# A change to a kernel

A Trainium2 kernel in raw Bass. Each change is traced through the code before it is run; then its result is given, and at the end why.

## The inputs

From the reference program:

~~~python
kernel_name = 'mk_vit_tower_cls_d4_tok_img1024_r4_e944b1'
~~~

The reference program's inputs, by name, type and shape:

~~~text
x: float32 [8, 256, 256, 1]
cls_tok: float32 [1, 1, 256]
L0_tok_Wa: float32 [1024, 1]
L0_tok_ba: float32 [1]
L0_tok_Wd1: float32 [3072, 3]
L0_tok_bd1: float32 [3]
L0_tok_Wd2: float32 [12288, 3]
L0_tok_bd2: float32 [3]
L0_tok_Wd3: float32 [49152, 3]
L0_tok_bd3: float32 [3]
L0_attn_Wk: float32 [64, 256]
L0_attn_Wv: float32 [64, 256]
L0_attn_Wq: float32 [64, 256]
L0_attn_Wg: float32 [1, 256]
L0_attn_bg: float32 [1]
L0_attn_Wo: float32 [256, 64]
L0_ffn_norm_scale: float32 [256]
L0_ffn_w_router: float32 [8, 256]
L0_ffn_w_up: float32 [8, 1024, 256]
L0_ffn_w_down: float32 [8, 256, 512]
L1_attn_Wq_down: float32 [256, 1024]
L1_attn_Wk_down: float32 [256, 1024]
L1_attn_Wv_down: float32 [256, 1024]
L1_attn_Wq_up_c: float32 [64, 8]
L1_attn_Wq_up_e: float32 [64, 8]
L1_attn_Wk_up_c: float32 [64, 8]
L1_attn_Wk_up_e: float32 [64, 8]
L1_attn_Wv_up: float32 [64, 16]
L1_attn_Wc: float32 [256, 256]
L1_ffn_w_router: float32 [16, 256]
L1_ffn_gate_up_proj: float32 [16, 256, 1024]
L1_ffn_down_proj: float32 [16, 512, 256]
L1_ffn_w_gate: float32 [512, 256]
L1_ffn_w_up: float32 [512, 256]
L1_ffn_w_down: float32 [256, 512]
L2_attn_Win_f: float32 [1024, 256]
L2_attn_convw_f: float32 [512, 4]
L2_attn_convb_f: float32 [512]
L2_attn_Wx_f: float32 [80, 512]
L2_attn_Wdt_f: float32 [512, 16]
L2_attn_bdt_f: float32 [512]
L2_attn_Alog_f: float32 [512, 32]
L2_attn_Dp_f: float32 [512]
L2_attn_Wout_f: float32 [256, 512]
L2_attn_ln_g_f: float32 [256]
L2_attn_ln_b_f: float32 [256]
L2_attn_Win_b: float32 [1024, 256]
L2_attn_convw_b: float32 [512, 4]
L2_attn_convb_b: float32 [512]
L2_attn_Wx_b: float32 [80, 512]
L2_attn_Wdt_b: float32 [512, 16]
L2_attn_bdt_b: float32 [512]
L2_attn_Alog_b: float32 [512, 32]
L2_attn_Dp_b: float32 [512]
L2_attn_Wout_b: float32 [256, 512]
L2_attn_ln_g_b: float32 [256]
L2_attn_ln_b_b: float32 [256]
L2_attn_Wfuse: float32 [256, 512]
L2_attn_bfuse: float32 [256]
L2_ffn_gate_w: float32 [8, 256]
L2_ffn_down_w: float32 [8, 64, 256]
L2_ffn_down_b: float32 [8, 64]
L2_ffn_up_w: float32 [8, 256, 64]
L2_ffn_up_b: float32 [8, 256]
L3_attn_W_Q: float32 [256, 256]
L3_attn_W_K: float32 [256, 256]
L3_attn_W_V: float32 [256, 256]
L3_attn_W_K_prime: float32 [256, 256]
L3_attn_W_O: float32 [256, 256]
L3_attn_alpha: float32 []
L3_ffn_router_w: float32 [32, 256]
L3_ffn_router_b: float32 [32]
L3_ffn_weights1: float32 [32, 256, 64]
L3_ffn_bias1: float32 [32, 64]
L3_ffn_weights2: float32 [32, 64, 256]
L3_ffn_bias2: float32 [32, 256]
~~~

## The kernel

This version passes the check below. Parts that the changes do not touch are left out, as marked.

~~~python
from contextlib import ExitStack
import numpy as np
import concourse.bass as bass
from concourse import mybir
F32 = mybir.dt.float32
BF16 = mybir.dt.bfloat16
U32 = mybir.dt.uint32
ALU = mybir.AluOpType
ACT = mybir.ActivationFunctionType
AX = mybir.AxisListType.X
P = 128
B = 8
# ... lines 13 to 15 left out
T = IMG + 1
# ... lines 17 to 19 left out
class Turn:
    def __init__(self, i, per, credit=0):
        self.i, self.per, self.credit = i, per, credit
    def __call__(self, n):
        return self.i * self.per + (n + self.credit)
def signal(nc, ctx, name):
    return ctx.enter_context(nc.semaphore(name))
# ... lines 27 to 39 left out
def settle(eng, k):
    eng.sem_inc(k.passed, 1)
# ... lines 42 to 69 left out
def section_tokens(nc, k, img, wa, wd, tok_b):
    rows = [IMG >> l for l in range(4)]
    cols = [8 >> l for l in range(4)]
    BB = 2
    G = 32
    with ExitStack() as ctx:
        sb = lambda name, shape: ctx.enter_context(nc.sbuf_tensor("tok_" + name, shape, F32))
# ... lines 77 to 97 left out
        with nc.Block() as block:
# ... lines 99 to 122 left out
            def _(dve):
# ... lines 124 to 133 left out
                for l in (1, 2, 3):
                    R, N = cols[l], rows[l]
                    L, Hh = lo[:, :, 0:R, 0:2 * N], hi[:, :, 0:R, 0:2 * N]
                    nc.vector.tensor_tensor(L, src[:, :, 0::2, :], src[:, :, 1::2, :], ALU.add)
                    link(nc.vector.tensor_tensor(Hh, src[:, :, 0::2, :], src[:, :, 1::2, :], ALU.subtract))
                    for bb in range(BB):
# ... lines 140 to 144 left out
                        last = nc.vector.tensor_tensor(det[l][:, bb, 2], H0, H1, ALU.subtract)
# ... lines 146 to 181 left out
                for bb in range(BB):
                    nc.vector.tensor_scalar_mul(low[3][:, bb], low[3][:, bb], ex[:, 18 + bb:19 + bb])
                    for j, l in enumerate((3, 2, 1)):
                        for s in range(3):
                            at = j * 6 + bb * 3 + s
                            last = nc.vector.tensor_scalar_mul(det[l][:, bb, s], det[l][:, bb, s], ex[:, at:at + 1])
                link(last)
                for l in (3, 2, 1):
                    R, N = cols[l], rows[l]
                    for bb in range(BB):
# ... lines 192 to 196 left out
                        last = nc.vector.tensor_tensor(H1, det[l][:, bb, 1], det[l][:, bb, 2], ALU.subtract)
                    link(last)
                    dst = low[l - 1] if l > 1 else pix
                    for bb in range(BB):
                        L, Hh = lo[:, bb, 0:R, 0:2 * N], hi[:, bb, 0:R, 0:2 * N]
                        nc.vector.tensor_tensor(dst[:, bb, 0::2, :], L, Hh, ALU.add)
                        last = nc.vector.tensor_tensor(dst[:, bb, 1::2, :], L, Hh, ALU.subtract)
# ... lines 204 to 209 left out
def layer_norm(nc, k, block, after=None):
    sq, rstd, ps = [k.ln_sq, k.ln_cen], k.ln_rstd, k.ln_ps
# ... lines 212 to 271 left out
def section_memory(nc, k, wqv, wk, wg, bg, wo):
# ... lines 273 to 276 left out
    with ExitStack() as ctx:
        sb = lambda name, shape: ctx.enter_context(nc.sbuf_tensor("mem_" + name, shape, F32))
        ps = lambda name, shape: ctx.enter_context(nc.psum_tensor("mem_" + name, shape, F32))
# ... lines 280 to 289 left out
        p_s, p_r = ps("ps", [P, BANK]), ps("pr", [P, BANK])
# ... lines 291 to 295 left out
        with nc.Block() as block:
# ... lines 297 to 382 left out
            def _(act):
# ... lines 384 to 406 left out
                nc.scalar.activation(gate[:], p_z[0:B, 0:T], ACT.Exp, bias=nbg[0:B, :], scale=-1.0).then_inc(s["exp_gate"], 1)
# ... lines 408 to 419 left out
            def _(dve):
                link = Link(dve, k.dve_link)
                def columns(i):
                    dve.wait_ge(s["spread"], i + 1)
                    nc.vector.tensor_scalar(dec[:, i % 2, 0:T], p_c[:, 0:T], ccol[:, 0, i:i + 1], 0.0, ALU.subtract, ALU.min)
                    nc.vector.tensor_scalar(dec[:, i % 2, T:S3], p_c[:, P:T], ccol[:, 1, i:i + 1], 0.0, ALU.subtract, ALU.min).then_inc(s["cols"], 1)
# ... lines 426 to 438 left out
                dve.wait_ge(s["w_in"], 16 * 5)
# ... lines 440 to 461 left out
RING, NB, NE = 3, 6, 4
# ... lines 463 to 501 left out
def section_attention(nc, k, tag, causal, scale, con, w_q, w_k, w_v, w_o, fold=None, rope=None, w_k2=None, alpha=None):
# ... lines 503 to 506 left out
    with ExitStack() as ctx:
        sb = lambda name, shape, dt=F32: ctx.enter_context(nc.sbuf_tensor(tag + "_" + name, shape, dt))
        ps = lambda name, shape: ctx.enter_context(nc.psum_tensor(tag + "_" + name, shape, F32))
# ... lines 510 to 524 left out
        maskb, eyeb = sb("maskb", [P, 2, 3 * P], BF16), sb("eyeb", [P, P], BF16)
# ... lines 526 to 536 left out
        free = [signal(nc, ctx, tag + "_free%d" % n) for n in range(RING)]
# ... lines 538 to 541 left out
        def read_out(eng, *key):
            eng.wait_ge(free[order[key] % RING], order[key] // RING + 1)
        def bank(*key):
            return ring[:, order[key] % RING]
        def released(ins, *key):
            ins.then_inc(free[order[key] % RING], 1)
# ... lines 548 to 553 left out
        with nc.Block() as block:
            @block.sync
            def _(sp):
                ld = lambda dst, src: sp.dma_start(dst, src).then_inc(s["w_in"], 16)
# ... lines 558 to 576 left out
            def _(pool):
                def last_token(i):
                    pool.wait_ge(k.ln_free, i + 2)
                    if i >= 2:
                        read_out(pool, "v", i - 2)
                    nc.gpsimd.tensor_copy(xl[:, i % 2], k.x[:, :, i, T - 1:T].broadcast_to([P, C, HEADS])).then_inc(s["xl_in"], 1)
                def last_value(i):
# ... lines 584 to 586 left out
                    nc.gpsimd.tensor_tensor(vlb[:, i % 2, :, :, 0:DH], vr[:, i % 2].rearrange("p (g j d) -> p g j d", j=J4, d=DH),
                                            eye16.rearrange("p (g j) -> p g j", j=J4).unsqueeze(3).broadcast_to([HEADS, G, J4, DH]), ALU.mult).then_inc(s["vl_in"], 1)
                def last_columns(u):
# ... lines 590 to 596 left out
                    hs = slice(J4 * g, J4 * g + J4)
# ... lines 598 to 613 left out
            def _(pe):
                taken = [0]
                def take(*key):
# ... lines 617 to 619 left out
                    if n >= RING:
                        pe.wait_ge(free[n % RING], n // RING)
# ... lines 622 to 625 left out
                pe.wait_ge(s["w_in"], 16 * n_in)
# ... lines 627 to 639 left out
                def project(u):
                    i, g = u // G, u % G
                    cols = slice(g * P, g * P + P)
# ... lines 643 to 661 left out
                def scores(u, a, jp):
# ... lines 663 to 670 left out
                    b1, b2 = (u + 1) % NB, u % NB
# ... lines 672 to 758 left out
                def last_out(i):
# ... lines 760 to 808 left out
            def _(act):
# ... lines 810 to 834 left out
                def take_values(u, a):
# ... lines 836 to 839 left out
                    nc.scalar.copy(os_[:, u % 2, a, :], po[:, ua % 2, 0:256]).then_inc(s["os_in"], 1)
# ... lines 841 to 879 left out
            def _(dve):
# ... lines 881 to 890 left out
                dve.wait_ge(s["w_in"], 16 * n_in)
# ... lines 892 to 964 left out
                def last_query_max(i):
                    done(dve, "lq", i)
                    link(nc.vector.tensor_reduce(mlq[:], bank("lq", i)[0:HEADS, 0:A, 0:T], AX, ALU.max))
                    nc.vector.tensor_scalar(nlq[:, i % 2, :], mlq[:], -scale, None, ALU.mult).then_inc(s["nlq_in"], 1)
# ... lines 969 to 1016 left out
                    if 0 <= u + 1 < U:
                        lower_query(u + 1)
        clear(nc, k, [*s.values(), *free])
DI, NS_, RK, KC = 512, 32, 16, 4
DJ = DI // P
NQ_ = 8
QN = NS_ // NQ_
# ... lines 1024 to 1029 stand in the diff
        w_in, w_x = sb("win", [P, C, 2 * DI]), sb("wx", [P, DJ, 2 * NS_ + RK])
        w_dt = sb("wdt", [2 * NS_ + RK, DI])
        w_out, w_fu = sb("wout", [P, DJ, D]), sb("wfu", [P, C, D])
        cols = sb("cols", [P, 2, DJ, KC + 3])
        a_n = sb("an", [P, 2, DJ, NS_])
        lnc = sb("lnc", [P, 2, 3, C])
        eye3 = sb("eye3", [3 * NS_, NS_])
        sel = sb("sel", [3 * NS_, NS_, P], BF16)
        uc2, zs2, dt2, dtu2 = (sb(n, [P, 2, DJ, T]) for n in ("uc", "zs", "dt", "dtu"))
# ... lines 1039 to 1057 stand in the diff
        SUB = 4 * NCH
        def image(u, d):
            return u - B * d
        def units(eng, body):
            body(0, 0, 0, None, 0)
            with eng.Fori(0, B // 2 - 1) as m:
                body(2 * m + 1, 1, 0, 0, 0)
# ... lines 1065 to 1071 left out
        def per_unit(eng, sem, u, per):
            n = [0]
            def link(ins):
                n[0] += 1
                assert n[0] <= per
                ins.then_inc(sem, 1)
                eng.wait_ge(sem, u * per + n[0])
            return link
        with nc.Block() as block:
            @block.sync
            def _(sp):
# ... lines 1083 to 1086 left out
                for dst, src in first:
                    sp.dma_start(dst, src).then_inc(s["w_in"], 16)
                sp.wait_ge(s["proj_done"], 8 * B)
                sp.wait_ge(s["xd_done"], B)
                sp.wait_ge(s["dt_done"], DJ * B)
                for dst, src in ((w_in[:], b["win"]), (w_x[:], b["wx"]), (w_dt[2 * NS_:], b["wdt"])):
                    sp.dma_start(dst, src).then_inc(s["in_back"], 16)
                sp.wait_ge(s["o_done"], B)
                sp.wait_ge(s["f_done"], B)
                for dst, src in ((w_out[:], b["wout"]), (w_fu[:], b["wfu"])):
                    sp.dma_start(dst, src).then_inc(s["out_back"], 16)
            @block.gpsimd
            def _(pool):
                pool.wait_ge(k.ln_free, B + 1)
                pool.sem_inc(s["hc_done"], 4)
                def take(u, d):
                    dst = k.xb[:, :, 0:T] if d == 0 else k.xb[:, :, T - 1::-1]
                    nc.gpsimd.tensor_copy(dst, k.x[:, :, bass.ds(image(u, d), 1), :].rearrange("p c o t -> p c (o t)")).then_inc(s["x_in"], 1)
                def lead(v):
                    nc.gpsimd.memset(e2[:, :, 0:3], 0.0)
                    nc.gpsimd.memset(dt2[:, v, :, 0:2], 0.0)
                    nc.gpsimd.memset(dtu2[:, v, :, 0:1], 0.0).then_inc(s["lead"], 1)
                def taps(u, v, pair):
                    link = per_unit(pool, s["conv_link"], u * 2 + pair, KC - 1)
                    pool.wait_ge(s["proj_free"], Turn(u, 8, 2)(2 * pair + 2))
# ... lines 1112 to 1114 left out
                def cut(u, m):
                    pool.wait_ge(s["part_set"], 2 * u + m + 1)
                    r = slice(0, 2 * NS_)
                    nc.gpsimd.tensor_tensor(rank[r, :], rank[r, :], part[:, m, :], ALU.subtract).then_inc(s["part_cut"], 1)
                def soften(u, v, j):
                    link = per_unit(pool, s["soft_link"], u * DJ + j, 5)
                    if j == 0:
                        pool.wait_ge(s["dt_exp"], u + 1)
                    link(nc.gpsimd.tensor_tensor(e1[:, j, :], e1[:, j, :], dtu2[:, v, j, :], ALU.mult))
                    link(nc.gpsimd.tensor_tensor(e1[:, j, :], e1[:, j, :], e2[:, j, :], ALU.subtract))
                    settle(pool, k)
                    link(nc.gpsimd.tensor_scalar_max(e1[:, j, :], e1[:, j, :], 0.0))
# ... lines 1127 to 1132 stand in the diff
                        j, q = n // QN, n % QN
                        if j == 0:
                            pool.wait_ge(s["c_free"], c_free(NQ_ * (q + 1)))
                        for half in range(2):
                            part_ = slice(4 * half, 4 * half + 4)
# ... lines 1138 to 1150 stand in the diff
                            if n == 3:
                                pool.wait_ge(s["dt_set"], Turn(u, DJ)(DJ))
                                settle(pool, k)
                                lead(1 - v)
                            if n in (5, 6):
                                taps(u + 1, 1 - v, n - 5)
                            if n in (9, 10):
# ... lines 1158 to 1161 left out
                                soften(u + 1, 1 - v, 1)
                take(0, 0)
                lead(0)
                for pair in range(2):
                    taps(0, 0, pair)
                for m in range(2):
                    cut(0, m)
# ... lines 1169 to 1174 stand in the diff
                pe.wait_ge(s["sel_set"], 1)
                pe.wait_ge(s["w_in"], 16 * 13)
                def project(u, n):
                    pe.wait_ge(s["proj_free"], Turn(u, 8, 2)(n - 1))
                    for c in range(C):
                        ins = nc.tensor.matmul(pm[:, n % 2, 0:T], w_in[:, c, n * P:n * P + P], k.xb[:, c, 0:T], start=(c == 0), stop=(c == C - 1))
                    ins.then_inc(s["proj_done"], 1)
                def b_c_rank(u, v):
                    pe.wait_ge(s["proj_free"], Turn(u, 8, 2)(8))
                    pe.wait_ge(s["uc_done"], u + 1)
                    for j in range(DJ):
                        ins = nc.tensor.matmul(pm[0:2 * NS_ + RK, 0, 0:T], w_x[:, j, :], uc2[:, v, j, :], start=(j == 0), stop=(j == DJ - 1))
                    ins.then_inc(s["xd_done"], 1)
                def time_step(u, j):
                    if j == 0:
                        pe.wait_ge(s["xd_out"], u + 1)
                    r = slice(2 * NS_, 2 * NS_ + RK)
                    if j >= 2:
                        pe.wait_ge(s["dt_free"], Turn(u, DJ)(j if j == 3 else 1))
# ... lines 1194 to 1208 stand in the diff
                    if m % 2 == 0:
                        pe.wait_ge(s["hc_done"], Turn(u, 2 * NCH, 4)(2 * n + m // 2 + 1))
                    if m == 0 and q == 0:
# ... lines 1212 to 1223 stand in the diff
                    if m == 3:
                        ins.then_inc(s["o_done"], 1)
                def mean(u):
                    pe.wait_ge(s["o_out"], u + 1)
                    for c in range(C):
                        ins = nc.tensor.matmul(pm[:, 1, 0:T], k.mean[:], k.ln_sq[:, c, :], start=(c == 0), stop=(c == C - 1))
                    ins.then_inc(s["t_done"], 1)
                def variance(u):
                    pe.wait_ge(s["sqd"], u + 1)
                    for c in range(C):
                        ins = nc.tensor.matmul(pm[:, 1, 0:T], k.mean[:], k.ln_sq[:, c, :], start=(c == 0), stop=(c == C - 1))
                    ins.then_inc(s["var"], 1)
                def fuse(u, c):
                    pe.wait_ge(s["normed"], u + 1)
                    for cc in range(C):
                        ins = nc.tensor.matmul(pm[:, c, 0:T], w_fu[:, cc, c * P:c * P + P], k.ln_cen[:, cc, :], start=(cc == 0), stop=(cc == C - 1))
                    if c == 0:
                        ins.then_inc(s["f_done"], 1)
                def body(u, v, d, before, after):
# ... lines 1243 to 1249 stand in the diff
                                spread_b(u, v, 4 * n + m + 2)
                            elif after is not None:
                                spread_b(u + 1, 1 - v, 4 * n + m + 2 - SUB)
                            if n >= 2:
                                total(u, n - 2, m)
                            elif before is not None:
                                total(u - 1, NCH - 2 + n, m)
                            if n < QN:
                                spread_c(u, v, NQ_ * n + 2 * m)
                                spread_c(u, v, NQ_ * n + 2 * m + 1)
                            if after is not None:
                                if (n, m) == (4, 0):
                                    if (after, d) == (1, 0):
                                        pe.wait_ge(s["in_back"], 16 * 3)
                                    pe.wait_ge(s["x_in"], u + 2)
                                    pe.wait_ge(s["c_free"], Turn(u, NS_, 2)(NS_))
                                if n in (4, 5) and m in (0, 2):
                                    project(u + 1, 2 * (n - 4) + m // 2)
                                if (n, m) in ((7, 1), (7, 2)):
                                    if m == 1 and before is not None:
# ... lines 1270 to 1274 left out
                                    b_c_rank(u + 1, 1 - v)
                                if n == 10 and m < 2:
                                    if m == 1 and before is not None:
                                        pe.wait_ge(s["cent"], u)
                                    time_step(u + 1, m)
                                if (n, m) in ((11, 0), (12, 0)):
                                    time_step(u + 1, n - 9)
# ... lines 1282 to 1288 stand in the diff
                                        if after is not None:
                                            pe.wait_ge(s["proj_free"], Turn(u + 1, 8, 2)(DJ))
                                        else:
                                            pe.wait_ge(s["c_free"], Turn(u, NS_, 2)(NS_))
                                    outward(u - 1, 1 - v, m)
                                if (n, m) == (9, 1):
                                    mean(u - 1)
                                if (n, m) == (11, 1):
                                    if after is not None:
                                        pe.wait_ge(s["dt_free"], Turn(u + 1, DJ)(2))
# ... lines 1299 to 1301 left out
                                if (n, m) == (13, 0):
                                    if after is not None:
                                        pe.wait_ge(s["dt_free"], Turn(u + 1, DJ)(DJ))
                                    fuse(u - 1, 0)
                    if (before, d) == (0, 1):
                        pe.wait_ge(s["out_back"], 16 * 2)
                pe.wait_ge(s["x_in"], 1)
                for n in range(8):
                    project(0, n)
# ... lines 1311 to 1317 stand in the diff
                last = UN - 1
                for n in (NCH - 2, NCH - 1):
                    for m in range(4):
                        total(last, n, m)
                pe.wait_ge(s["f_out"], last + 2)
                for m in range(4):
                    outward(last, 1, m)
                mean(last)
                variance(last)
                fuse(last, 1)
                fuse(last, 0)
            @block.scalar
            def _(act):
                ln_scalar(act)
                link = Link(act, k.act_link)
                act.wait_ge(s["w_in"], 16 * 13)
                act.wait_ge(s["rates"], 1)
                link(nc.scalar.activation(a_n[:], a_n[:], ACT.Exp))
                link(nc.scalar.mul(a_n[:], a_n[:], -1.0))
                act.sem_inc(s["proj_free"], 2)
                act.sem_inc(s["c_free"], 2)
                def take_u(u, v, d, n):
                    if n == 0:
                        act.wait_ge(s["lead"], u + 1)
                    act.wait_ge(s["proj_done"], Turn(u, 8)(n + 1))
                    for m, dst in enumerate((e2[:, n, 3:T], dt2[:, v, n, 2:T], dtu2[:, v, n, 1:T])):
                        nc.scalar.activation(dst, pm[:, n % 2, 0:T - (KC - 1 - m)], ACT.Copy, scale=cols[:, d, n, m:m + 1])
                    nc.scalar.activation(e1[:, n, :], pm[:, n % 2, 0:T], ACT.Identity, bias=cols[:, d, n, KC:KC + 1], scale=cols[:, d, n, KC - 1:KC]).then_inc(s["proj_free"], 1)
                def take_z(u, v):
                    for n in range(DJ):
                        act.wait_ge(s["proj_done"], Turn(u, 8)(DJ + n + 1))
                        nc.scalar.activation(zs2[:, v, n, :], pm[:, n % 2, 0:T], ACT.Silu).then_inc(s["proj_free"], 1)
                    act.wait_ge(s["conv_link"], Turn(u, 2 * (KC - 1))(2 * (KC - 1)))
                    nc.scalar.activation(uc2[:, v], e1[:], ACT.Silu).then_inc(s["uc_done"], 1)
                    act.preload_act_table_set("natural_log_exp_and_others")
                def take_rank(u):
                    act.wait_ge(s["xd_done"], u + 1)
                    nc.scalar.copy(rank[:], pm[0:2 * NS_ + RK, 0, 0:T]).then_inc(s["xd_out"], 1)
                    act.wait_ge(s["xd_out"], u + 1)
                    nc.scalar.copy(part[:, 0, :], rank[0:2 * NS_, :]).then_inc(s["part_set"], 1)
                def second(u):
                    act.wait_ge(s["part_cut"], 2 * u + 1)
                    nc.scalar.copy(part[:, 1, :], rank[0:2 * NS_, :]).then_inc(s["part_set"], 1)
                def stack(u, v):
                    act.wait_ge(s["part_cut"], 2 * u + 2)
# ... lines 1363 to 1366 left out
                    ins.then_inc(s["stacked"], 1)
                def take_dt(u, v, d, j):
                    act.wait_ge(s["dt_done"], Turn(u, DJ)(j + 1))
                    src = pm[:, int(j == 1), 0:T]
                    nc.scalar.activation(dt2[:, v, j, :], src, ACT.Relu, bias=cols[:, d, j, KC + 1:KC + 2])
                    nc.scalar.activation(e1[:, j, :], src, ACT.Abs, bias=cols[:, d, j, KC + 1:KC + 2]).then_inc(s["dt_free"], 1)
                def soften(u, v):
                    hlink = per_unit(act, s["act_head"], u, 2)
                    act.wait_ge(s["dt_free"], Turn(u, DJ)(DJ))
# ... lines 1376 to 1379 left out
                def take_out(u):
                    act.wait_ge(s["o_done"], u + 1)
                    nc.scalar.copy(k.ln_sq[:], pm[:, :, 0:T]).then_inc(s["o_out"], 1)
                def square(u):
                    act.wait_ge(s["cent"], u + 1)
                    nc.scalar.activation(k.ln_sq[:], k.ln_cen[:], ACT.Square).then_inc(s["sqd"], 1)
                def root(u):
                    act.wait_ge(s["var"], u + 1)
                    per_unit(act, s["act_tail"], u, 1)(nc.scalar.activation(k.ln_rstd[:], pm[:, 1, 0:T], ACT.Ln, bias=k.eps[:, 0:1]))
                    nc.scalar.activation(pm[:, 1, 0:T], k.ln_rstd[:], ACT.Exp, scale=-0.5).then_inc(s["std"], 1)
                def affine(u, d):
                    act.wait_ge(s["scaled"], u + 1)
                    for c in range(C):
                        ins = nc.scalar.activation(k.ln_cen[:, c, :], k.ln_cen[:, c, :], ACT.Identity, bias=lnc[:, d, 1, c:c + 1], scale=lnc[:, d, 0, c:c + 1])
                    ins.then_inc(s["normed"], 1)
                def decay(u, v, d, n, m, free):
                    j, q = n // QN, n % QN
                    if q == 0 and m == 0:
                        act.wait_ge(s["dt_set"], Turn(u, DJ)(j + 1))
                    if free is not None:
# ... lines 1400 to 1417 stand in the diff
                            take_u(u + 1, 1 - v, after, 3)
                        if n == 7 and before is not None:
                            take_out(u - 1)
                        if n == 10 and before is not None:
                            square(u - 1)
                        if n == 11 and before is not None:
                            root(u - 1)
                        if n == 12 and before is not None:
                            affine(u - 1, before)
                        for m in range(4):
                            free = Turn(u, SUB, 4)(4 * (n - 1) + m + 1) if n or before is not None else None
                            if n + 1 < NCH:
                                decay(u, v, d, n + 1, m, free)
                            elif after is not None:
                                decay(u + 1, 1 - v, after, 0, m, free)
                            if n < QN:
# ... lines 1434 to 1445 stand in the diff
                            if n == 5:
                                take_u(u + 1, 1 - v, after, 1)
                                take_u(u + 1, 1 - v, after, 2)
                            if n == 7:
                                take_z(u + 1, 1 - v)
                            if n == 9:
                                take_rank(u + 1)
                            if n == 10:
                                take_dt(u + 1, 1 - v, after, 0)
                                take_dt(u + 1, 1 - v, after, 1)
                                second(u + 1)
                            if n == 11:
                                take_dt(u + 1, 1 - v, after, 2)
                            if n == 12:
                                take_dt(u + 1, 1 - v, after, 3)
                                soften(u + 1, 1 - v)
# ... lines 1462 to 1468 stand in the diff
                take_rank(0)
                for j in range(DJ):
                    take_dt(0, 0, 0, j)
# ... lines 1472 to 1483 stand in the diff
                affine(last, 1)
            @block.vector
            def _(dve):
# ... lines 1487 to 1492 stand in the diff
                nc.vector.tensor_copy(sel[:], eye3[:].unsqueeze(2).broadcast_to([3 * NS_, NS_, P])).then_inc(s["sel_set"], 1)
                dve.sem_inc(s["b_free"], 4)
                dve.sem_inc(s["y_free"], 2)
                dve.sem_inc(s["ys_done"], 2)
# ... lines 1497 to 1505 stand in the diff
                def scale(u):
                    dve.wait_ge(s["std"], u + 1)
                    nc.vector.tensor_tensor(k.ln_cen[:], k.ln_cen[:], pm[:, 1, 0:T].unsqueeze(1).broadcast_to([P, C, T]), ALU.mult).then_inc(s["scaled"], 1)
                def add(u, d):
                    dve.wait_ge(s["f_done"], u + 1)
                    for c in range(C):
                        hb = k.h[:, c, bass.ds(image(u, d), 1), :].rearrange("p o t -> p (o t)")
                        if d == 0:
                            ins = nc.vector.scalar_tensor_tensor(out=hb, in0=pm[:, c, 0:T], scalar=lnc[:, 0, 2, c:c + 1], in1=hb, op0=ALU.add, op1=ALU.add)
                        else:
                            ins = nc.vector.tensor_tensor(hb, hb, pm[:, c, T - 1::-1], ALU.add)
                    ins.then_inc(s["f_out"], 1)
                def product(u, v, p):
                    j = p // (4 * QN)
                    if p % (4 * QN) == 0:
# ... lines 1521 to 1527 stand in the diff
                        j = n // QN
                        for m in range(4):
                            p = 4 * n + m
                            if p + 1 < SUB:
                                product(u, v, p + 1)
                            elif after is not None:
# ... lines 1534 to 1552 stand in the diff
                                    scale(u - 1)
                                if (n, m) == (13, 2):
                                    add(u - 1, before)
                product(0, 0, 0)
# ... lines 1557 to 1562 stand in the diff
        clear(nc, k, s.values())
def section_adapters(nc, k, w_g, w_d, b_d, w_u, b_u):
    E, BN = 8, 64
    HC = E * BN // P
    with ExitStack() as ctx:
        sb = lambda name, shape, dt=F32: ctx.enter_context(nc.sbuf_tensor("ada_" + name, shape, dt))
        ps = lambda name, shape: ctx.enter_context(nc.psum_tensor("ada_" + name, shape, F32))
# ... lines 1570 to 1574 left out
        st = sb("st", [B, 4])
# ... lines 1576 to 1583 left out
        py = k.ln_ps
        s = {n: signal(nc, ctx, "ada_" + n) for n in "w_in pooled logits sm_in sm_out diag_set spread gates_set h_done h_act h_scaled y_done y_out".split()}
        ln_tensor, ln_scalar, ln_vector = layer_norm(nc, k, None)
        with nc.Block() as block:
            @block.sync
            def _(sp):
                for dst, src in ((wg[:], w_g), (wd[:], w_d), (wu[:], w_u), (bd[:], b_d), (bu[:], b_u), (iota[:], k.iota[0:E].partition_broadcast(P))):
                    sp.dma_start(dst, src).then_inc(s["w_in"], 16)
            @block.tensor
            def _(pe):
                def down(i, half):
                    if i:
                        pe.wait_ge(s["h_act"], 2 * i + half - 1)
# ... lines 1597 to 1610 left out
                pe.wait_ge(s["w_in"], 16 * 6)
# ... lines 1612 to 1625 left out
            def _(act):
                ln_scalar(act)
                act.wait_ge(s["sm_in"], 1)
                nc.scalar.activation(ex[:], lg[:], ACT.Exp).then_inc(s["sm_out"], 1)
                act.wait_ge(s["w_in"], 16 * 6)
# ... lines 1631 to 1640 left out
            def _(dve):
# ... lines 1642 to 1646 left out
                def scale(i):
# ... lines 1648 to 1660 left out
                nc.vector.tensor_scalar(lg[:], pl[0:B, 0:E], st[:, 0:1], None, ALU.subtract).then_inc(s["sm_in"], 1)
                dve.wait_ge(s["w_in"], 16 * 6)
# ... lines 1663 to 1677 left out
                nc.vector.tensor_tensor(diag[:], wt[:].unsqueeze(1).broadcast_to([B, B, E]), k.ident[0:B, 0:B].unsqueeze(2).broadcast_to([B, B, E]), ALU.mult).then_inc(s["diag_set"], 1)
# ... lines 1679 to 1695 left out
NCK = -(-NTOK // P)
# ... lines 1697 to 1699 left out
NCK = -(-NTOK // P)
def chunk_width(m):
    return min(P, NTOK - m * P)
def section_sparse(nc, k, tag, E, top, w_router, w_up, w_down, b_router=None, scale=None, shared=False):
# ... lines 1704 to 1712 left out
    with ExitStack() as ctx:
        sb = lambda name, shape, dt=F32: ctx.enter_context(nc.sbuf_tensor(tag + "_" + name, shape, dt))
        ps = lambda name, shape: ctx.enter_context(nc.psum_tensor(tag + "_" + name, shape, F32))
# ... lines 1716 to 1725 left out
        mx, st, gt = sb("mx", [P, 2, NCK]), sb("st", [P, NCK]), sb("gt", [P, 3, NCK])
# ... lines 1727 to 1776 left out
        with nc.Block() as block:
            @block.sync
            def _(sp):
# ... lines 1780 to 1782 left out
                if rms:
                    sp.dma_start(sc[:], scale).then_inc(s["r_in"], 16)
# ... lines 1785 to 1790 left out
                sp.dma_start(x_dram.rearrange("(r p) d -> p r d", p=P), zero[:].unsqueeze(1).broadcast_to([P, NBLK, D])).then_inc(s["zeroed"], 16)
# ... lines 1792 to 1839 left out
            def _(pe):
                def mean(i):
                    if i >= 2:
                        pe.wait_ge(s["cent"], i - 1)
# ... lines 1844 to 1846 left out
                def variance(i):
                    pe.wait_ge(s["sqd"], i + 1)
# ... lines 1849 to 1852 left out
                    ins.then_inc(s["var"], 1)
                def turn_and_route(i):
                    if i == 0:
                        pe.wait_ge(s["rw_set"], 1)
                    for m in chunks_of[i]:
                        w = chunk_width(m)
                        at = slice(m * P, m * P + w)
                        pe.wait_ge(s["free"], i + 1)
# ... lines 1861 to 1979 left out
            def _(act):
                act.preload_act_table_set("natural_log_exp_and_others")
                def square(i):
                    act.wait_ge(s["cent"], i + 1)
                    if i >= 2:
                        act.wait_ge(s["var"], i - 1)
                    nc.scalar.activation(sq[i % 2][:], k.x[:, :, i, :], ACT.Square).then_inc(s["sqd"], 1)
                def root(i):
                    act.wait_ge(s["var"], i + 1)
                    if i >= 2:
                        act.wait_ge(s["free"], i - 1)
# ... lines 1991 to 1994 left out
                    nc.scalar.activation(rstd[:, i % 2], rstd[:, i % 2], ACT.Exp, scale=-0.5).then_inc(s["std"], 1)
                def take_tokens(i):
                    for m in chunks_of[i]:
                        w = chunk_width(m)
                        act.wait_ge(s["turned"], m + 1)
                        nc.scalar.copy(tok[0:w, m, :], pl[0:w, m % 2, 0:2 * E + D]).then_inc(s["tok_out"], 1)
# ... lines 2001 to 2009 left out
                if glu:
                    act.wait_ge(s["gate_in"], 1)
                    nc.scalar.activation(gt[:, 2, :], gt[:, 2, :], ACT.Exp).then_inc(s["exp_in"], 1)
                if top == "sigmoid1":
                    act.wait_ge(s["gate_set"], 1)
                    act.wait_ge(s["tok_out"], NCK)
                    for m in range(NCK):
                        w = chunk_width(m)
                        nc.scalar.activation(tok[0:w, m, rows], tok[0:w, m, rows], ACT.Copy, scale=gt[0:w, 0, m:m + 1]).then_inc(s["tok_set"], 1)
# ... lines 2019 to 2027 left out
                def take_rows(b):
# ... lines 2029 to 2031 left out
                    nc.scalar.copy(xt[:, b % 2].rearrange("p c t -> p (c t)"), px(b)[:, 0:D]).then_inc(s["xt_in"], 1)
# ... lines 2033 to 2043 left out
                def take_result(b):
# ... lines 2045 to 2047 left out
                    nc.scalar.activation(yo[:, b % YR, :], pl[:, 1, 0:D], ACT.Copy if glu else ACT.Relu).then_inc(s["y_in"], 1)
# ... lines 2049 to 2060 left out
            def _(dve):
# ... lines 2062 to 2082 left out
                def center(i):
                    dve.wait_ge(s["mean"], i + 1)
                    nc.vector.tensor_tensor(k.x[:, :, i, :], k.h[:, :, i, :], pu[:, i % 2, 0, 0:T].unsqueeze(1).broadcast_to([P, C, T]), ALU.subtract).then_inc(s["cent"], 1)
                def normalize(i):
                    dve.wait_ge(s["std"], i + 1)
# ... lines 2088 to 2098 left out
                    ins.then_inc(s["free"], 1)
# ... lines 2100 to 2216 left out
def build(nc, a, out, last):
    with ExitStack() as ctx:
        sb = lambda name, shape, dt=F32: ctx.enter_context(nc.sbuf_tensor(name, shape, dt))
# ... lines 2220 to 2232 left out
        k.ident = sb("ident", [P, P])
# ... lines 2234 to 2236 left out
        k.ln_ps = ctx.enter_context(nc.psum_tensor("ln_ps", [P, 2, BANK], F32))
# ... lines 2238 to 2300 left out
def layouts(i):
# ... lines 2302 to 2351 left out
    a["sel"] = np.tile(np.eye(NS_, dtype=np.float32), (3, 1))
# ... lines 2353 to 2379 left out
~~~

## The check

Each version is built for the chip and then run in the instruction-level simulator with its race detector on. The run must end, and the outputs must be finite and agree with the reference within bounds. A version can fail by a data race, a semaphore race, a deadlock, NaN or inf, wrong values, a read of memory that it has not written, or a refusal by the build. The simulator fills memory that was never written with NaN and refuses most reads of bytes that still belong to an earlier tile.

## Change 1, to the kernel above

~~~diff
--- before.py
+++ after.py
@@ -1024,6 +1024,7 @@
 TU = T + KC - 1
 def section_mamba(nc, k, con, dirs, bfuse):
     UN = 2 * B
+    L = T - 1
     with ExitStack() as ctx:
         sb = lambda name, shape, dt=F32: ctx.enter_context(nc.sbuf_tensor("ssm_" + name, shape, dt))
         ps = lambda name, shape: ctx.enter_context(nc.psum_tensor("ssm_" + name, shape, F32))
@@ -1039,19 +1040,22 @@
         part = sb("part", [2 * NS_, 2, T], BF16)
         bst2, cst2 = sb("bst", [3 * NS_, 2, T], BF16), sb("cst", [3 * NS_, 2, T], BF16)
         rank = sb("rank", [2 * NS_ + RK, T])
-        cb = sb("cb", [P, NS_, T])
+        cb = sb("cb", [P, NS_, L])
         eyeb = sb("eyeb", [3 * NS_, NS_], BF16)
-        b0 = sb("b0", [P, 2, NS_])
-        da = sb("da", [P, 2, NQ_, T - 1])
-        hs = sb("hs", [P, 2, NQ_, T])
-        hc = sb("hc", [P, 2, NQ_, T])
+        da = sb("da", [P, 2, NQ_, L])
+        hs = sb("hs", [P, 2, NQ_, L])
+        hc = sb("hc", [P, 2, NQ_, L])
+        bc_l = sb("bcl", [P, 2, 2, NS_])
+        h_l = sb("hl", [P, 2, DJ, NS_])
+        da_l, t_l = sb("dal", [P, DJ, NS_]), sb("tl", [P, DJ, NS_])
+        y_l = sb("yl", [P, 2, DJ])
         e1, e2 = sb("e1", [P, DJ, T]), sb("e2", [P, DJ, T])
-        pb = ps("pb", [P, 4, 2, T - 1])
+        pb = ps("pb", [P, 4, 2, L])
         py = ps("py", [P, 2, BANK])
         pm = k.ln_ps
-        names = ("w_in sel_set rates in_back out_back x_in proj_done proj_free lead uc_done xd_done xd_out part_set part_cut stacked first_done first_out h_first dt_done "
+        names = ("w_in sel_set rates in_back out_back x_in proj_done proj_free lead uc_done xd_done xd_out part_set part_cut stacked last_bc last_out rate_l decay_l sum_l y_last z_last dt_done "
                  "dt_free dt_exp dt_set c_done c_free b_done b_free da_done b_set hc_done y_free ys_done o_done o_out "
-                 "t_done cent sqd var std scaled normed f_done f_out conv_link soft_link main_link act_head act_tail").split()
+                 "t_done cent sqd var std scaled normed f_done f_out conv_link soft_link last_link main_link act_head act_tail").split()
         s = {n: signal(nc, ctx, "ssm_" + n) for n in names}
         ln_tensor, ln_scalar, ln_vector = layer_norm(nc, k, None)
         NCH = DJ * QN
@@ -1127,6 +1131,17 @@
                     link(nc.gpsimd.tensor_tensor(e1[:, j, :], e1[:, j, :], e2[:, j, :], ALU.add))
                     link(nc.gpsimd.tensor_tensor(dt2[:, v, j, :], dt2[:, v, j, :], e1[:, j, :], ALU.add))
                     nc.gpsimd.tensor_tensor(dtu2[:, v, j, :], dt2[:, v, j, :], uc2[:, v, j, :], ALU.mult).then_inc(s["dt_set"], 1)
+                def last_rate(u, v, d):
+                    nc.gpsimd.tensor_tensor(da_l[:], a_n[:, d], dt2[:, v, :, L:T].broadcast_to([P, DJ, NS_]), ALU.mult).then_inc(s["rate_l"], 1)
+                def last_token(u, v):
+                    link = per_unit(pool, s["last_link"], u, 3)
+                    over_j = lambda ap: ap.unsqueeze(1).broadcast_to([P, DJ, NS_])
+                    link(nc.gpsimd.tensor_tensor(t_l[:], dtu2[:, v, :, L:T].broadcast_to([P, DJ, NS_]), over_j(bc_l[:, v, 0]), ALU.mult))
+                    pool.wait_ge(s["decay_l"], u + 1)
+                    settle(pool, k)
+                    link(nc.gpsimd.tensor_tensor(h_l[:, v], h_l[:, v], da_l[:], ALU.mult))
+                    link(nc.gpsimd.tensor_tensor(t_l[:], t_l[:], h_l[:, v], ALU.add))
+                    nc.gpsimd.tensor_tensor(t_l[:], t_l[:], over_j(bc_l[:, v, 1]), ALU.mult).then_inc(s["sum_l"], 1)
                 def body(u, v, d, before, after):
                     scanned, summed, c_free = Turn(u, SUB, 4), Turn(u, NCH, 2), Turn(u, NS_, 2)
                     for n in range(NCH):
@@ -1138,13 +1153,18 @@
                             pool.wait_ge(s["b_free"], scanned(4 * n + 2 * half + 2))
                             if half == 0:
                                 pool.wait_ge(s["y_free"], summed(n - 1))
-                            else:
-                                settle(pool, k)
+                            settle(pool, k)
+                            nc.gpsimd.tensor_copy(h_l[:, v, j, q * NQ_ + 4 * half:q * NQ_ + 4 * half + 4], hs[:, n % 2, part_, L - 1])
                             nc.gpsimd.tensor_tensor(hc[:, n % 2, part_], hs[:, n % 2, part_], cb[:, q * NQ_ + 4 * half:q * NQ_ + 4 * half + 4, :], ALU.mult).then_inc(s["hc_done"], 1)
                         if n == 0:
                             soften(u, v, 2)
                         if n == 2:
                             soften(u, v, 3)
+                        if before is not None:
+                            if n == 1:
+                                last_rate(u - 1, 1 - v, before)
+                            if n == 3:
+                                last_token(u - 1, 1 - v)
                         if after is not None:
                             if n == 1:
                                 take(u + 1, after)
@@ -1169,6 +1189,8 @@
                 for j in range(2):
                     soften(0, 0, j)
                 units(pool, body)
+                last_rate(UN - 1, 1, 1)
+                last_token(UN - 1, 1)
             @block.tensor
             def _(pe):
                 ln_tensor(pe)
@@ -1194,15 +1216,17 @@
                     nc.tensor.matmul(pm[:, int(j == 1), 0:T], w_dt[r, j * P:j * P + P], rank[r, :], start=True, stop=True).then_inc(s["dt_done"], 1)
                 def spread_c(u, v, n):
                     pe.wait_ge(s["c_free"], Turn(u, NS_, 2)(n - 1))
-                    nc.tensor.matmul(pm[:, n % 2, 0:T], sel[:, n, :], cst2[:, v, :], start=True, stop=True).then_inc(s["c_done"], 1)
-                def first_b(u, v):
+                    nc.tensor.matmul(pm[:, n % 2, 0:L], sel[:, n, :], cst2[:, v, 0:L], start=True, stop=True).then_inc(s["c_done"], 1)
+                def spread_last(u, v):
                     pe.wait_ge(s["stacked"], u + 1)
-                    nc.tensor.matmul(pm[:, 0, 0:NS_], bst2[:, v, 0:1].broadcast_to([3 * NS_, P]), eyeb[:], start=True, stop=True).then_inc(s["first_done"], 1)
+                    for m, src in enumerate((bst2, cst2)):
+                        ins = nc.tensor.matmul(pm[:, 0, m * NS_:m * NS_ + NS_], src[:, v, L:T].broadcast_to([3 * NS_, P]), eyeb[:], start=True, stop=True)
+                    ins.then_inc(s["last_bc"], 1)
                 def spread_b(u, v, p):
                     pe.wait_ge(s["b_free"], Turn(u, SUB, 4)(p - 3))
                     for o in range(2):
                         st = 2 * (p % (NS_ // 2)) + o
-                        ins = nc.tensor.matmul(pb[:, p % 4, o, :], sel[:, st, :], bst2[:, v, 1:T], start=True, stop=True)
+                        ins = nc.tensor.matmul(pb[:, p % 4, o, :], sel[:, st, :], bst2[:, v, 0:L], start=True, stop=True)
                     ins.then_inc(s["b_done"], 1)
                 def total(u, n, m):
                     j, q = n // QN, n % QN
@@ -1212,12 +1236,13 @@
                         pe.wait_ge(s["ys_done"], Turn(u, DJ, 2)(j - 1))
                     for o in range(2):
                         st = 2 * m + o
-                        ins = nc.tensor.matmul(py[:, j % 2, 0:T], k.ident[:], hc[:, n % 2, st, :], start=(q == 0 and st == 0), stop=(q == QN - 1 and st == NQ_ - 1))
+                        ins = nc.tensor.matmul(py[:, j % 2, 0:L], k.ident[:], hc[:, n % 2, st, :], start=(q == 0 and st == 0), stop=(q == QN - 1 and st == NQ_ - 1))
                     if m == 3:
                         ins.then_inc(s["y_free"], 1)
                 def outward(u, v, m):
                     if m == 0:
                         pe.wait_ge(s["ys_done"], Turn(u, DJ, 2)(DJ))
+                        pe.wait_ge(s["z_last"], u + 1)
                     c = m // 2
                     for j in (2 * (m % 2), 2 * (m % 2) + 1):
                         ins = nc.tensor.matmul(pm[:, c, 0:T], w_out[:, j, c * P:c * P + P], zs2[:, v, j, :], start=(j == 0), stop=(j == DJ - 1))
@@ -1243,7 +1268,7 @@
                     if before is not None:
                         pe.wait_ge(s["f_out"], u + 1)
                     pe.wait_ge(s["dt_free"], Turn(u, DJ)(DJ))
-                    pe.wait_ge(s["first_out"], u + 1)
+                    pe.wait_ge(s["last_out"], u + 1)
                     for n in range(NCH):
                         for m in range(4):
                             if 4 * n + m + 2 < SUB:
@@ -1282,7 +1307,7 @@
                                 if (n, m) == (14, 2):
                                     if before is not None:
                                         pe.wait_ge(s["f_out"], u + 2)
-                                    first_b(u + 1, 1 - v)
+                                    spread_last(u + 1, 1 - v)
                             if before is not None:
                                 if n == 6:
                                     if m == 0:
@@ -1311,7 +1336,7 @@
                 b_c_rank(0, 0)
                 for j in range(DJ):
                     time_step(0, j)
-                first_b(0, 0)
+                spread_last(0, 0)
                 for p in range(2):
                     spread_b(0, 0, p)
                 units(pe, body)
@@ -1400,18 +1425,14 @@
                         act.wait_ge(s["b_free"], free)
                     for o in range(2):
                         st = q * NQ_ + 2 * m + o
-                        ins = nc.scalar.activation(da[:, n % 2, 2 * m + o, :], dt2[:, v, j, 1:T], ACT.Exp, scale=a_n[:, d, j, st:st + 1])
+                        ins = nc.scalar.activation(da[:, n % 2, 2 * m + o, 1:L], dt2[:, v, j, 1:L], ACT.Exp, scale=a_n[:, d, j, st:st + 1])
                     ins.then_inc(s["da_done"], 1)
-                def take_first(u, v):
-                    act.wait_ge(s["first_done"], u + 1)
-                    nc.scalar.copy(b0[:, v, :], pm[:, 0, 0:NS_]).then_inc(s["first_out"], 1)
-                def start(u, v, n, free):
-                    j, q = n // QN, n % QN
-                    if n == 0:
-                        act.wait_ge(s["first_out"], u + 1)
-                    if free is not None:
-                        act.wait_ge(s["hc_done"], free)
-                    nc.scalar.activation(hs[:, n % 2, :, 0], b0[:, v, q * NQ_:q * NQ_ + NQ_], ACT.Copy, scale=dtu2[:, v, j, 0:1]).then_inc(s["h_first"], 1)
+                def take_last(u, v):
+                    act.wait_ge(s["last_bc"], u + 1)
+                    nc.scalar.copy(bc_l[:, v], pm[:, 0, 0:2 * NS_].rearrange("p (m n) -> p m n", m=2)).then_inc(s["last_out"], 1)
+                def decay_last(u):
+                    act.wait_ge(s["rate_l"], u + 1)
+                    nc.scalar.activation(da_l[:], da_l[:], ACT.Exp).then_inc(s["decay_l"], 1)
                 def body(u, v, d, before, after):
                     for n in range(NCH):
                         if n == 6 and after is not None:
@@ -1434,12 +1455,9 @@
                                 for o in range(2):
                                     st = NQ_ * n + 2 * m + o
                                     act.wait_ge(s["c_done"], Turn(u, NS_)(st + 1))
-                                    nc.scalar.copy(cb[:, st, :], pm[:, st % 2, 0:T]).then_inc(s["c_free"], 1)
-                        free = Turn(u, 2 * NCH, 4)(2 * n) if n or before is not None else None
-                        if n + 1 < NCH:
-                            start(u, v, n + 1, free)
-                        elif after is not None:
-                            start(u + 1, 1 - v, 0, free)
+                                    nc.scalar.copy(cb[:, st, :], pm[:, st % 2, 0:L]).then_inc(s["c_free"], 1)
+                        if n == 2 and before is not None:
+                            decay_last(u - 1)
                         if after is not None:
                             if n == 4:
                                 take_u(u + 1, 1 - v, after, 0)
@@ -1462,7 +1480,7 @@
                             if n == 13:
                                 stack(u + 1, 1 - v)
                             if n == 14:
-                                take_first(u + 1, 1 - v)
+                                take_last(u + 1, 1 - v)
                 for n in range(DJ):
                     take_u(0, 0, 0, n)
                 take_z(0, 0)
@@ -1472,12 +1490,12 @@
                 second(0)
                 soften(0, 0)
                 stack(0, 0)
-                take_first(0, 0)
+                take_last(0, 0)
                 for m in range(4):
                     decay(0, 0, 0, 0, m, None)
-                start(0, 0, 0, None)
                 units(act, body)
                 last = UN - 1
+                decay_last(last)
                 take_out(last)
                 square(last)
                 root(last)
@@ -1487,6 +1505,7 @@
                 ln_vector(dve)
                 dve.wait_ge(k.ln_free, B + 1)
                 link = Link(dve, k.dve_link)
+                link(nc.vector.memset(da[:, :, :, 0:1], 0.0))
                 dve.wait_ge(s["w_in"], 16 * 13)
                 nc.vector.tensor_scalar_min(a_n[:], a_n[:], 83.0).then_inc(s["rates"], 1)
                 nc.vector.tensor_copy(eyeb[:], eye3[:])
@@ -1497,9 +1516,20 @@
                 dve.sem_inc(s["f_out"], 2)
                 def out_chunk(u, v, d, j):
                     dve.wait_ge(s["y_free"], Turn(u, NCH, 2)((j + 1) * QN))
-                    nc.vector.scalar_tensor_tensor(out=py[:, j % 2, 0:T], in0=uc2[:, v, j, :], scalar=cols[:, d, j, KC + 2:KC + 3], in1=py[:, j % 2, 0:T], op0=ALU.mult, op1=ALU.add).then_inc(s["main_link"], 1)
+                    nc.vector.scalar_tensor_tensor(out=py[:, j % 2, 0:L], in0=uc2[:, v, j, 0:L], scalar=cols[:, d, j, KC + 2:KC + 3], in1=py[:, j % 2, 0:L], op0=ALU.mult, op1=ALU.add).then_inc(s["main_link"], 1)
                     dve.wait_ge(s["main_link"], Turn(u, DJ)(j + 1))
-                    nc.vector.tensor_tensor(zs2[:, v, j, :], zs2[:, v, j, :], py[:, j % 2, 0:T], ALU.mult).then_inc(s["ys_done"], 1)
+                    nc.vector.tensor_tensor(zs2[:, v, j, 0:L], zs2[:, v, j, 0:L], py[:, j % 2, 0:L], ALU.mult).then_inc(s["ys_done"], 1)
+                def out_last(u, v, d, step):
+                    if step == 0:
+                        dve.wait_ge(s["sum_l"], u + 1)
+                        nc.vector.tensor_reduce(y_l[:, 0, :], t_l[:], AX, ALU.add)
+                        nc.vector.tensor_tensor(y_l[:, 1, :], uc2[:, v, :, L], cols[:, d, :, KC + 2], ALU.mult).then_inc(s["y_last"], 1)
+                    if step == 1:
+                        dve.wait_ge(s["y_last"], 2 * u + 1)
+                        nc.vector.tensor_tensor(y_l[:, 0, :], y_l[:, 0, :], y_l[:, 1, :], ALU.add).then_inc(s["y_last"], 1)
+                    if step == 2:
+                        dve.wait_ge(s["y_last"], 2 * u + 2)
+                        nc.vector.tensor_tensor(zs2[:, v, :, L], zs2[:, v, :, L], y_l[:, 0, :], ALU.mult).then_inc(s["z_last"], 1)
                 def center(u):
                     dve.wait_ge(s["t_done"], u + 1)
                     nc.vector.tensor_tensor(k.ln_cen[:], k.ln_sq[:], pm[:, 1, 0:T].unsqueeze(1).broadcast_to([P, C, T]), ALU.subtract).then_inc(s["cent"], 1)
@@ -1521,7 +1551,7 @@
                         dve.wait_ge(s["dt_set"], Turn(u, DJ)(j + 1))
                     b2 = pb[:, p % 4]
                     dve.wait_ge(s["b_done"], Turn(u, SUB)(p + 1))
-                    nc.vector.tensor_tensor(b2, b2, dtu2[:, v, j:j + 1, 1:T].broadcast_to([P, 2, T - 1]), ALU.mult).then_inc(s["b_set"], 1)
+                    nc.vector.tensor_tensor(b2, b2, dtu2[:, v, j:j + 1, 0:L].broadcast_to([P, 2, L]), ALU.mult).then_inc(s["b_set"], 1)
                 def body(u, v, d, before, after):
                     for n in range(NCH):
                         q = n % QN
@@ -1534,19 +1564,17 @@
                                 product(u + 1, 1 - v, 0)
                             if m % 2 == 0:
                                 dve.wait_ge(s["hc_done"], Turn(u, 2 * NCH, 4)(2 * n + m // 2 - 3))
-                            if m == 0:
-                                dve.wait_ge(s["h_first"], Turn(u, NCH)(n + 1))
                             dve.wait_ge(s["da_done"], Turn(u, SUB)(p + 1))
                             dve.wait_ge(s["b_set"], Turn(u, SUB)(p + 1))
-                            for o in range(2):
-                                st = 2 * m + o
-                                ins = nc.vector.tensor_tensor_scan(hs[:, n % 2, st, 1:T], da[:, n % 2, st, :], pb[:, p % 4, o, :], hs[:, n % 2, st, 0:1], ALU.mult, ALU.add)
-                            ins.then_inc(s["b_free"], 1)
+                            two = lambda ap: ap.rearrange("p s t -> p (s t)")
+                            nc.vector.tensor_tensor_scan(two(hs[:, n % 2, 2 * m:2 * m + 2, :]), two(da[:, n % 2, 2 * m:2 * m + 2, :]), two(pb[:, p % 4]), 0.0, ALU.mult, ALU.add).then_inc(s["b_free"], 1)
                             if m == 0 and q == 2 and j:
                                 out_chunk(u, v, d, j - 1)
                             if before is not None:
                                 if (n, m) == (2, 0):
                                     out_chunk(u - 1, 1 - v, before, DJ - 1)
+                                if n == 5 and m < 3:
+                                    out_last(u - 1, 1 - v, before, m)
                                 if (n, m) == (9, 3):
                                     center(u - 1)
                                 if (n, m) == (11, 2):
@@ -1557,6 +1585,8 @@
                 units(dve, body)
                 last = UN - 1
                 out_chunk(last, 1, 1, DJ - 1)
+                for step in range(3):
+                    out_last(last, 1, 1, step)
                 center(last)
                 scale(last)
                 add(last, 1)
~~~

### Trace

1. Hunks in order.
- `L = T - 1` is added.
- `cb`, `hs` and `hc` shrink to L columns. `da` keeps L. `b0` goes. `bc_l`, `h_l`, `da_l`, `t_l` and `y_l` arrive. Semaphores `first_done first_out h_first` go, and `last_bc last_out rate_l decay_l sum_l y_last z_last last_link` come.
- Pool: `last_rate`, `last_token`, a small copy from `hs[..., L-1]` into `h_l` before each `hc` product, and `settle` in both halves.
- PE: `spread_c`, `spread_b` and `total` over columns 0:L; `spread_last` replaces `first_b`; `outward` waits on `z_last`.
- Activation: decay writes `da` columns 1:L; `take_last` and `decay_last` replace `take_first` and `start`, so its `hc_done` wait disappears.
- Vector: a memset of `da` column 0, `out_chunk` over 0:L, `out_last`, `product` over 0:L, and one scan over two states with initial 0.0.

2. Recurrence. Does one scan over two states leak the first state into the second? `two(...)` walks 2*L elements. At each row's column 0, `da` is 0 from `link(nc.vector.memset(da[:, :, :, 0:1], 0.0))`, and decay writes only `1:L`, so the zero survives. There state = 0*previous + b, with b = B_0*dtu_0, since `spread_b` and `product` now both start at column 0. `dtu2` column 0 is first cleared by `lead`, but the full-row product ending `soften` overwrites it. Column 1 uses dt at time 1, which matches. The memset precedes `rates`, which Activation awaits before any decay. No leak.

3. Last token. The state at time L-1 is `hs[..., L-1]`, copied to `h_l[:, v, j, q*8+4*half : +4]`; four q values and two halves fill 32 states for each of four j. `last_token` forms dtu_L*B_L, h*exp(a*dt_L), their sum, then times C_L. `tensor_reduce` over X turns [P, DJ, NS_] into [P, DJ], and `out_last` adds uc_L times the skip column and multiplies `zs2[..., L]`. B_L and C_L come from `src[:, v, L:T]` against `eyeb`, which sums the three bf16 parts. This is the same quantity that the full scan gave.

4. PSUM in `spread_last`. Two start=True matmuls write columns 0:32 and 32:64 of one bank. The second clears bits, not data, as the Trainium skill states in "PSUM — Partial Sum Buffer". Neither group accumulates afterwards, so both halves are intact. The Activation copy waits `last_bc`, incremented by the second; matmuls complete in order. Bank 0 is free because the (14, 2) call keeps its `f_out` wait of u+2.

5. Counts. `last_link` allows 3 per unit and is called 3 times (product, h product, sum), so the assertion holds and waits are 3u+1 to 3u+3. `y_last` gets two increments a unit: step 0 gives 2u+1, step 1 waits for it and gives 2u+2, step 2 waits for that. `rate_l`, `decay_l`, `sum_l` and `z_last` gain one per unit and are awaited at u+1. `b_free` formerly rose once per pair of scans and now rises once per joined scan: still 64 a unit.

6. Do the removed waits protect anything? The old `start` waited on `hc_done`, which could have guarded `cb`. Activation copies `cb` states of q=0 at n=0 of unit u; Pool last reads them at n=12 of u-1. Before the copy, `decay(..., free)` waits for 4*(0-1)+0+1 plus credit, meaning scan (15, 0) of u-1. That scan waited on `hc_done` for chunk 13. At n=3 the copy needs chunk 15 of u-1 read; scan (2, 0) waited on chunk 0 of u. The guard is always one chunk ahead. `hs` column 0 is no longer written by Activation, so `h_first` has nothing left to order.

7. Is the new `hs` read ordered against the next scan into the slot? The copy carries no increment; the following `hc` product increments `hc_done`. Each Q7 core takes its queue in order, and an instruction completes only when all eight cores have finished, so the later completion implies the earlier. Scan (n, m) waits for 32u+2n+m//2+1, exactly the half read two chunks earlier, credit 4 included.
The same reasoning covers `h_l` read in `last_token`: in the loop, Pool at n=1 waits for scans that awaited chunk 15 of the previous unit. At the end, `rate_l` and the first `last_link` wait follow the copies on the same queue. Each core also reads only its own partitions.

8. Reuse of the v slots. `last_rate(u-1)` reads `dt2[:, 1-v]` at n=1 and `last_token` reads `dtu2[:, 1-v]` at n=3, before `lead(1-v)` in that same chunk. Activation writes those tiles for u+1 only after `lead` reaches u+2. `out_last(u-1)` reads `uc2[:, 1-v]` at Vector n=5. The overwrite by `take_z(u+1)` comes after Activation's n=7 decay, which awaited scan p=27 (n=6), later on the Vector queue. `zs2[:, 1-v]` is read by `outward` after `z_last` and rewritten only after later projections. `t_l` is rewritten a unit later, behind `b_free`. `bc_l[:, v]` is rewritten at n=14, after its n=3 read. All ordered.

9. Deadlock? Activation stops at the end of n=2 for `rate_l`, which Pool gives at n=1. Pool there needs scans to p=7, c copies to 16 and total 15 of u-1; Activation has already issued decays to chunk 3 and c copies through n=2. Pool at n=3 then needs `decay_l`, already reachable, plus scans to p=15. Vector at (5, 0) waits for `sum_l` from Pool n=3, which needs no Vector work past n=3. PE at (6, 0) waits for `z_last` from Vector (5, 2), which needs products up to 23; PE has already issued `spread_b` 26. In the tail, Pool and Activation exchange `rate_l` and `decay_l` before Activation's `take_out`, and PE issues the final totals before `outward`. No cycle.

10. First unit: `before` is None, so no `last_*` read precedes its writer. All of `h_l`, `bc_l`, `da_l` and `t_l` are filled before being read. `hs` is wholly written by the scan.

11. Legality. Pool touches only SBUF. The scan has one PSUM tensor input, `pb`, and an immediate initial value. The new Vector products take SBUF inputs on the same start partition. Broadcasts go from size-1 axes. The new tiles take 512+1024+512+512+32 = 2592 bytes; 512 bytes are returned from `b0`, `cb`, `hs` and `hc` (256+128+64+64) if NS_=32. Growth is about 2 KiB; the total depends on left-out allocations. `Link`'s body is also left out; the added call uses it as Activation's two calls do.

12. Weighing. No printed line yields a fault. The riskiest access is the unsignalled `h_l` copy reading `hs`, closed by the in-order Pool completion behind `hc_done`; next is `cb` reuse without the removed wait, closed by decay's `b_free`. The forecast is a pass, with residual doubt in left-out helpers and SBUF total.

Verdict before the run: it passes the check (chance of passing: 87 in 100).

### Result

The version passed the check. It also gave the right result on a Trainium2 chip.

## Why change 1 passed

A near version failed with a data race:

~~~text
RaceCondition: Single-core race (core 0)
WRITE(ssm_hs) without proper synchronization with prior op READ(ssm_hs) which is Pool instruction #199, but this WRITE is only synchronized with Pool instructions through #198.
Prior Instruction I-11728 :  PL TensorCopy out=[dt.float32@ssm_hl_set:[[256, 128], [1, 8]]] in=[dt.float32@ssm_hs_set+255:[[4096, 128], [256, 8]]] 
[cut]
~~~

From that version to this one:

~~~diff
--- before.py
+++ after.py
@@ -1154,7 +1154,6 @@
                             if half == 0:
                                 pool.wait_ge(s["y_free"], summed(n - 1))
-                            else:
-                                settle(pool, k)
-                                nc.gpsimd.tensor_copy(h_l[:, v, j, q * NQ_:q * NQ_ + NQ_], hs[:, n % 2, :, L - 1])
+                            settle(pool, k)
+                            nc.gpsimd.tensor_copy(h_l[:, v, j, q * NQ_ + 4 * half:q * NQ_ + 4 * half + 4], hs[:, n % 2, part_, L - 1])
                             nc.gpsimd.tensor_tensor(hc[:, n % 2, part_], hs[:, n % 2, part_], cb[:, q * NQ_ + 4 * half:q * NQ_ + 4 * half + 4, :], ALU.mult).then_inc(s["hc_done"], 1)
                         if n == 0:
~~~

The riskiest point is the added read `hs[:, n % 2, part_, L - 1]`, which has no increment of its own. It precedes the `hc` product of the same half on the Pool queue, and that product raises `hc_done`. By the code, half h of chunk n brings the count to 32u+2n+h+5. Scan (n+2, m) waits for 32u+2n+m//2+5, so m = 0, 1 are released by half 0 and m = 2, 3 by half 1. Each copy now reads only its half's four states ahead of that increment.

The near version read all eight states in half 1. The message shows this: `[256, 8]` from offset 255, output `[1, 8]`. Half 0's product had already released the scans that overwrite states 0 to 3, so the READ of `ssm_hs` as Pool #199 was uncovered by a WRITE synchronized "through #198". That #198 is half 0's product and the writer scan (n+2, 0) or (n+2, 1) is likely; the message names neither.

The deciding rule is from the Trainium skill: each Q7 core takes its queue in order ("TensorE: Matmul & The Clock Gate"), and completion needs all eight ("GPSIMD Engine Reference"). A later product's completion therefore covers the earlier copy, while an earlier product's does not. The near version on a chip: not run.

The trace in hindsight. The forecast was right. Step 7 decided it: it matched the unsignalled copy to "exactly the half read two chunks earlier", and recounting gives the same 32u+2n+m//2+1. Rechecked: step 6's scan (15, 0) and chunk 13, step 8's p=27, step 9's 7, 15, 23 and 26, and step 11's 2592 and 512 bytes. The pass settles, for the check, the doubts of step 11 over the left-out SBUF total and `Link`'s body. The separate chip run gave the right result, which supports it there. Step 7 did not say that a copy of both halves at once would fail; the near run shows that.

To carry over. When a read without its own increment is added on Pool before a signalling instruction, check that the read touches only what that increment releases, and nothing that an earlier increment has already released to the writer.
